# A change to a kernel

A Trainium2 kernel in raw Bass. Each change is traced through the code before it is run; then its result is given, and at the end why.

## The inputs

The reference program's inputs, by name, type and shape:

~~~text
L0_attn_a_x: float32 [2, 512, 256]
L0_attn_a_block_values: float32 [128, 64, 64, 16]
L0_attn_a_cols: int32 [128]
L0_attn_a_rows: int32 [128]
L0_attn_b_Wq: float32 [2048, 256]
L0_attn_b_Wk: float32 [512, 256]
L0_attn_b_Wv: float32 [512, 256]
L0_attn_b_Wo: float32 [256, 2048]
L0_attn_b_q_scale: float32 [128]
L0_attn_b_k_scale: float32 [128]
L0_ffn_gate_w: float32 [16, 256]
L0_ffn_w13: float32 [16, 352, 256]
L0_ffn_w2: float32 [16, 256, 176]
L0_ffn_sw13: float32 [704, 256]
L0_ffn_sw2: float32 [256, 352]
~~~

## The kernel

This version passes the check below. Parts that the changes do not touch are left out, as marked.

~~~python
from contextlib import ExitStack
import concourse.bass as bass
from concourse import mybir
F32 = mybir.dt.float32
F32R = mybir.dt.float32r
BF16 = mybir.dt.bfloat16
I32 = mybir.dt.int32
ALU = mybir.AluOpType
ACT = mybir.ActivationFunctionType
AX_X = mybir.AxisListType.X
P = 128
B, C, D = 2, 512, 256
NT = B * C // P
GC = C // P
KH = D // P
NBLK, BS, KS = 128, 64, 16
NCB = C // BS
NST = KS // 2
HO = BS // 2
XPITCH = 272
NE, EI, TOPK = 16, 176, 6
NRT = NE * EI // P
SI = 2 * EI
SHARED = (SI - 2 * P, P, P)
NSH = len(SHARED)
NTILE = NSH + NRT
HALF = B * C // 2
NH, NKV, HD = 16, 4, 128
REP = NH // NKV
NU = B * REP
NQ = C // P
POFF = [P * (j * (j + 1) // 2) for j in range(NQ + 1)]
TOFF = [P * sum(NQ - i for i in range(k)) for k in range(NQ + 1)]
LN_EPS = 1e-5
QK_EPS = 1e-6
MASKED = -1e30
def layernorm_engines(tag, ctx, nc, cm, pm, ps):
    sb = lambda n, s, d: ctx.enter_context(nc.sbuf_tensor(f"{tag}_{n}", s, d))
# ... lines 39 to 44 left out
    X = pm["X"]
# ... lines 46 to 63 left out
    def pool(g):
        g.wait_ge(s["var_ready"], 1)
        g.tensor_tensor(rstd[:], var_eps[:], pm["minus_half"][:, 0:NT], ALU.pow).then_inc(s["rstd_ready"], 1)
# ... lines 67 to 73 left out
    def scalar(a):
        for b in range(KH * 2):
            kh, half = b % KH, b // KH
            a.wait_ge(s["xt_ready"], b + 1)
            a.activation(xt_hi[:, kh, half * HALF:half * HALF + HALF], ps[b][:], ACT.Copy).then_inc(s["xt_hi_done"], 1)
    return xt_hi, xt_lo, s["xt_lo_done"], dict(vector=vector, pool=pool, tensor=tensor, scalar=scalar)
def conv_phase(nc, cm, pm, ps, ins, wconv):
    with ExitStack() as ctx:
        sb = lambda n, s, d: ctx.enter_context(nc.sbuf_tensor(f"cv_{n}", s, d))
# ... lines 83 to 93 left out
        ones = sb("ones", [P, 1], F32)
# ... lines 95 to 104 left out
        X = pm["X"]
        block = ctx.enter_context(nc.Block())
        BANKS = 4
        OB = HO // BANKS
        @block.sync
        def _(sp):
            sp.dma_start(colrow[:, 0:1], ins["cols"].rearrange("(n a) -> n a", a=1)).then_inc(s["cr_in"], 16)
            sp.dma_start(colrow[:, 1:2], ins["rows"].rearrange("(n a) -> n a", a=1)).then_inc(s["cr_in"], 16)
            for h in range(4):
                sp.dma_start(raw[h][:], wconv[h]).then_inc(raw_in[h], 16)
            with sp.Fori(1, NST // 2) as i:
                for h in range(4):
                    sp.wait_ge(s["summed"], i * 4 * BANKS + (h - 4 + 1) * BANKS)
                    sp.dma_start(raw[h][:], wconv[bass.ds(i * 4 + h, 1)].rearrange("a n f -> (a n) f"))\
                      .then_inc(raw_in[h], 16)
# ... lines 120 to 149 left out
        def _(g):
            g.iota(pair_iota[:], pattern=[[1, NCB * NCB]], base=0, channel_multiplier=0).then_inc(s["iota_done"], 1)
            g.memset(ones[:], 1.0).then_inc(s["const_done"], 1)
            g.memset(zeros[:], 0.0).then_inc(s["const_done"], 1)
            g.memset(pm["minus_half"][:], -0.5).then_inc(s["const_done"], 1)
            g.memset(pm["ident"][:], 0.0).then_inc(s["const_done"], 1)
            g.memset(pm["ident_b"][:], 0.0).then_inc(s["const_done"], 1)
            g.memset(pm["causal"][:], 0.0).then_inc(s["const_done"], 1)
            g.memset(xc_hi[:].bitcast(F32), 0.0).then_inc(s["pads_ready"], 1)
            g.memset(xc_lo[:].bitcast(F32), 0.0).then_inc(s["pads_ready"], 1)
            g.wait_ge(s["const_done"], 6)
            for m in (pm["ident"], pm["ident_b"]):
                g.affine_select(out=m[:], in_=m[:], compare_op=ALU.not_equal, fill=1.0, base=0,
                                pattern=[[-1, P]], channel_multiplier=1)
            g.affine_select(out=pm["causal"][:], in_=pm["causal"][:], compare_op=ALU.is_ge, fill=MASKED, base=0,
                            pattern=[[-1, P]], channel_multiplier=1)
            g.wait_ge(s["var_ready"], 1)
            g.tensor_tensor(rstd[:], var_eps[:], pm["minus_half"][:, 0:B * NCB], ALU.pow).then_inc(s["rstd_ready"], 1)
# ... lines 168 to 275 left out
def ffn_phase(nc, cm, pm, ps, ins, tag, out):
    with ExitStack() as ctx:
        sb = lambda n, s, d: ctx.enter_context(nc.sbuf_tensor(f"{tag}_{n}", s, d))
        xt_hi, xt_lo, xt_done, ln = layernorm_engines(tag, ctx, nc, cm, pm, ps)
        WC = KH * 2 * P
# ... lines 281 to 292 left out
        NEP = NE + 2
# ... lines 294 to 301 left out
        w_in = [cm(f"{tag}_w_in{i}") for i in range(2)]
        X = pm["X"]
        pg, pu, py = ps[0:2], ps[2:4], ps[4:8]
        block = ctx.enter_context(nc.Block())
        @block.sync
        def _(sp):
            sp.dma_start(gw[:], ins["gate_w"]).then_inc(s["gw_in"], 16)
            def load(m, slot, w13, w2, rows):
                sp.dma_start(wraw[slot][:, 0:KH * 2 * rows], w13).then_inc(w_in[slot], 16)
                sp.dma_start(wraw[slot][0:rows, WC:WC + D], w2).then_inc(w_in[slot], 16)
            r0 = 0
            for m, rows in enumerate(SHARED):
                if m >= 2:
                    sp.wait_ge(s["w2_lo_done"], m - 1)
                load(m, m % 2, ins[f"sw13_{m}"], ins["sw2"][r0:r0 + rows, :], rows)
                r0 += rows
            with sp.Fori(0, NRT // 2) as i:
                for u in range(2):
                    sp.wait_ge(s["w2_lo_done"], i * 2 + (NSH + u - 1))
                    load(None, (NSH + u) % 2, ins["w13"][bass.ds(i * 2 + u, 1)].rearrange("a p f -> (a p) f"),
                         ins["w2"][bass.ds(i * 2 + u, 1)].rearrange("a p f -> (a p) f"), P)
            if out is not None:
                for q in range(4):
                    sp.wait_ge(s["x_added"], q + 1)
                    b, g0 = divmod(2 * q, GC)
                    sp.dma_start(out[b].rearrange("(g p) t -> p g t", p=P)[:, g0:g0 + 2, :],
                                 X[:, 2 * q:2 * q + 2, :]).then_inc(s["out_done"], 16)
                sp.wait_ge(s["out_done"], 64)
        def weight_views(slot, rows):
            v13 = [x[slot][:, 0:KH * 2 * rows].rearrange("p (k g f) -> p k g f", k=KH, g=2) for x in (w_hi, w_lo)]
            v2 = [x[slot][0:rows, WC:WC + D] for x in (w_hi, w_lo)]
            return v13, v2
# ... lines 334 to 393 left out
            def scale(n, half):
                g.wait_ge(s["act_done"], n + 1)
                g.tensor_tensor(scaled[half][:], act[half][:], gate_rows[:, half * HALF:(half + 1) * HALF],
                                ALU.mult).then_inc(s["scaled_done"], 1)
# ... lines 398 to 423 left out
            def spread(x, n=NE):
                return x[:].unsqueeze(2).to_broadcast([P, NT, n])
# ... lines 426 to 498 left out
                v.tensor_tensor(dst, dst, py[q][:], ALU.add).then_inc(s["x_added"], 1)
# ... lines 500 to 561 left out
def attention_phase(nc, cm, pm, ps, ins):
    with ExitStack() as ctx:
        sb = lambda n, s, d: ctx.enter_context(nc.sbuf_tensor(f"at_{n}", s, d))
        xt_hi, xt_lo, xt_done, ln = layernorm_engines("at", ctx, nc, cm, pm, ps)
        GW = (REP + 2) * HD
        wraw = sb("wraw", [P, KH * GW], F32)
        wq_hi, wq_lo = sb("wq_hi", [P, KH, GW], F32R), sb("wq_lo", [P, KH, GW], F32R)
        oraw = sb("oraw", [P, REP * D], F32)
        wo_hi, wo_lo = sb("wo_hi", [P, REP, D], F32R), sb("wo_lo", [P, REP, D], F32R)
        scales, kq_scale = sb("scales", [P, 2], F32), sb("kq_scale", [P, 1], F32)
        ones = sb("ones", [P, 1], F32)
        ksum, ksum_eps, krs = sb("ksum", [P, NT], F32), sb("ksum_eps", [P, NT], F32), sb("krs", [P, NT], F32)
        ksq = sb("ksq", [P, NT, HD], F32)
        kn = sb("kn", [P, NT, HD], F32)
# ... lines 576 to 578 left out
        qsq = sb("qsq", [P, 2, C], F32)
        qsum, qrs = sb("qsum", [P, 2, NQ], F32), sb("qrs", [P, 2, NQ], F32)
        smax, sbias = sb("smax", [P, 2, NQ], F32), sb("sbias", [P, 2, NQ], F32)
        rsum, rrec = sb("rsum", [P, 2, NQ], F32), sb("rrec", [P, 2, NQ], F32)
        prob = sb("prob", [P, 2, POFF[NQ]], F32)
        pt_hi, pt_lo = sb("pt_hi", [P, 2, TOFF[NQ]], F32R), sb("pt_lo", [P, 2, TOFF[NQ]], F32R)
        ot_hi, ot_lo = sb("ot_hi", [P, NU, C], F32R), sb("ot_lo", [P, NU, C], F32R)
        s = {n: cm(f"at_{n}") for n in (
            "scale_in", "scale_ready", "ones_ready", "w_in", "o_in", "group_free", "wq_hi_done", "wq_lo_done",
            "wo_hi_done", "wo_lo_done", "kv_ready", "ksum_done", "ksum_eps_done", "krs_done", "kn_done", "kt_ready",
            "kt_hi_done", "kt_lo_done", "v_hi_done", "v_lo_done", "q_ready", "qsq_done", "qt_hi_done", "qt_lo_done",
            "qsum_ready", "qsum_done", "qrs_done", "s_ready", "max_done", "bias_done", "exp_done", "rec_done",
            "prob_done", "pt_ready", "pt_hi_done", "pt_lo_done", "o_ready", "ot_hi_done", "ot_lo_done", "y_ready",
            "x_added")}
        X = pm["X"]
        S_BANK = ((0, 0), (0, P), (1, 0), (2, 0))
        QSUM_COL = 3 * P
        Q_BANK, T_BANK, O_BANK, Y_BANK = 3, 4, 7, 4
        T_CUTS = (0, TOFF[1], TOFF[2], TOFF[4])
        block = ctx.enter_context(nc.Block())
        def steps_of(k):
            return (k if k < NU else None, k - 1 if 1 <= k <= NU else None, k - 2 if 2 <= k <= NU + 1 else None,
                    k + 1 if k + 1 < NU else None)
        @block.sync
        def _(sp):
            sp.dma_start(scales[:, 0:1], ins["q_scale"].rearrange("(d a) -> d a", a=1)).then_inc(s["scale_in"], 16)
            sp.dma_start(scales[:, 1:2], ins["k_scale"].rearrange("(d a) -> d a", a=1)).then_inc(s["scale_in"], 16)
            sp.dma_start(wraw[:], ins["wqkv"][0]).then_inc(s["w_in"], 16)
            sp.dma_start(oraw[:], ins["wo"][0]).then_inc(s["o_in"], 16)
            with sp.Fori(1, NKV) as g:
                sp.wait_ge(s["wq_lo_done"], g)
                sp.dma_start(wraw[:], ins["wqkv"][bass.ds(g, 1)].rearrange("a p f -> (a p) f")).then_inc(s["w_in"], 16)
                sp.wait_ge(s["wo_lo_done"], g)
                sp.dma_start(oraw[:], ins["wo"][bass.ds(g, 1)].rearrange("a p f -> (a p) f")).then_inc(s["o_in"], 16)
        @block.scalar
        def _(a):
            ln["scalar"](a)
            with a.Fori(0, NKV) as g:
                a.wait_ge(s["w_in"], g * 16 + 16)
                a.wait_ge(s["group_free"], g + 1)
                a.activation(wq_hi[:].rearrange("p k f -> p (k f)"), wraw[:], ACT.Copy).then_inc(s["wq_hi_done"], 1)
                a.wait_ge(s["o_in"], g * 16 + 16)
                a.activation(wo_hi[:].rearrange("p h d -> p (h d)"), oraw[:], ACT.Copy).then_inc(s["wo_hi_done"], 1)
                for q in range(4):
                    a.wait_ge(s["kv_ready"], g * 4 + (q + 1))
                    kv = ps[4 + q][:].rearrange("p (t f) -> p t f", t=2)
                    for j in range(2):
                        tt = 2 * q + j
                        a.activation(ksq[:, tt, :], kv[:, j, 0:HD], ACT.Square, accum_out=ksum[:, tt:tt + 1])\
                         .then_inc(s["ksum_done"], 1)
                    a.activation(v_hi[:, 2 * q:2 * q + 2, :], kv[:, :, HD:2 * HD], ACT.Copy).then_inc(s["v_hi_done"], 1)
                def query(u):
                    a.wait_ge(s["q_ready"], g * NU + (u + 1))
                    a.activation(qsq[:, u % 2, :], ps[Q_BANK][:], ACT.Square).then_inc(s["qsq_done"], 1)
                    a.activation(qt_hi[:, u % 2, :], ps[Q_BANK][:], ACT.Copy).then_inc(s["qt_hi_done"], 1)
                query(0)
                a.wait_ge(s["scale_ready"], 1)
                for b in range(B):
                    a.wait_ge(s["kt_ready"], g * B + (b + 1))
                    a.activation(kt_hi[:, b, :], ps[b][:], ACT.Copy, scale=kq_scale[:, 0:1]).then_inc(s["kt_hi_done"], 1)
                for k in range(NU + 2):
                    score, turn, value, ahead = steps_of(k)
                    if score is not None:
                        a.wait_ge(s["bias_done"], g * NU + (score + 1))
                        if score >= 2:
                            a.wait_ge(s["pt_ready"], g * 3 * NU + 3 * (score - 1))
                        for j in range(NQ):
                            bank, col = S_BANK[j]
                            n = P * (j + 1)
                            sl = score % 2
                            a.activation(prob[:, sl, POFF[j]:POFF[j + 1]], ps[bank][:, col:col + n], ACT.Exp,
                                         bias=sbias[:, sl, j:j + 1], scale=qrs[:, sl, j:j + 1],
                                         accum_out=rsum[:, sl, j:j + 1]).then_inc(s["exp_done"], 1)
                    if ahead is not None:
                        query(ahead)
                    if value is not None:
                        a.wait_ge(s["o_ready"], g * NU + (value + 1))
                        a.activation(ot_hi[:, value, :], ps[O_BANK][:], ACT.Copy).then_inc(s["ot_hi_done"], 1)
                    if turn is not None:
                        for c in range(3):
                            a.wait_ge(s["pt_ready"], g * 3 * NU + (3 * turn + c + 1))
                            n = T_CUTS[c + 1] - T_CUTS[c]
                            a.activation(pt_hi[:, turn % 2, T_CUTS[c]:T_CUTS[c + 1]], ps[T_BANK + c][:, 0:n], ACT.Copy)\
                             .then_inc(s["pt_hi_done"], 1)
        @block.gpsimd
        def _(p):
            p.memset(ones[:], 1.0).then_inc(s["ones_ready"], 1)
            ln["pool"](p)
            with p.Fori(0, NKV) as g:
                p.wait_ge(s["ksum_eps_done"], g + 1)
                p.tensor_tensor(krs[:], ksum_eps[:], pm["minus_half"][:, 0:NT], ALU.pow).then_inc(s["krs_done"], 1)
                for u in range(NU):
                    p.wait_ge(s["qsum_done"], g * NU + (u + 1))
                    p.tensor_tensor(qrs[:, u % 2, :], qsum[:, u % 2, :], pm["minus_half"][:, 0:NQ], ALU.pow)\
                     .then_inc(s["qrs_done"], 1)
                    if u == 0:
                        p.wait_ge(s["wo_hi_done"], g + 1)
                        p.tensor_tensor(wo_lo[:].rearrange("p h d -> p (h d)"), oraw[:],
                                        wo_hi[:].rearrange("p h d -> p (h d)").bitcast(F32), ALU.subtract)\
                         .then_inc(s["wo_lo_done"], 1)
        @block.vector
        def _(v):
            v.wait_ge(s["scale_in"], 32)
            v.tensor_tensor(kq_scale[:], scales[:, 0:1], scales[:, 1:2], ALU.mult).then_inc(s["scale_ready"], 1)
            ln["vector"](v)
            v.sem_inc(s["group_free"], 1)
            with v.Fori(0, NKV) as g:
                v.wait_ge(s["wq_hi_done"], g + 1)
                v.tensor_tensor(wq_lo[:].rearrange("p k f -> p (k f)"), wraw[:],
                                wq_hi[:].rearrange("p k f -> p (k f)").bitcast(F32), ALU.subtract)\
                 .then_inc(s["wq_lo_done"], 1)
                v.wait_ge(s["ksum_done"], g * NT + NT)
                v.tensor_scalar(ksum_eps[:], ksum[:], 1.0 / HD, QK_EPS, ALU.mult, ALU.add).then_inc(s["ksum_eps_done"], 1)
                for q in range(4):
                    v.wait_ge(s["v_hi_done"], g * 4 + (q + 1))
                    kv = ps[4 + q][:].rearrange("p (t f) -> p t f", t=2)
                    v.tensor_tensor(v_lo[:, 2 * q:2 * q + 2, :], kv[:, :, HD:2 * HD],
                                    v_hi[:, 2 * q:2 * q + 2, :].bitcast(F32), ALU.subtract).then_inc(s["v_lo_done"], 1)
                v.wait_ge(s["krs_done"], g + 1)
                for tt in range(NT):
                    kv = ps[4 + tt // 2][:].rearrange("p (t f) -> p t f", t=2)
                    v.tensor_scalar(kn[:, tt, :], kv[:, tt % 2, 0:HD], krs[:, tt:tt + 1], None, ALU.mult)\
                     .then_inc(s["kn_done"], 1)
                def query_low(u):
                    v.wait_ge(s["qt_hi_done"], g * NU + (u + 1))
                    v.tensor_tensor(qt_lo[:, u % 2, :], ps[Q_BANK][:], qt_hi[:, u % 2, :].bitcast(F32), ALU.subtract)\
                     .then_inc(s["qt_lo_done"], 1)
                def query_sum(u):
                    v.wait_ge(s["qsum_ready"], g * NU + (u + 1))
                    v.tensor_scalar(qsum[:, u % 2, :], ps[1][:, QSUM_COL:QSUM_COL + NQ], HD * QK_EPS, None, ALU.add)\
                     .then_inc(s["qsum_done"], 1)
                query_low(0)
                for b in range(B):
                    v.wait_ge(s["kt_hi_done"], g * B + (b + 1))
                    v.scalar_tensor_tensor(out=kt_lo[:, b, :], in0=ps[b][:], scalar=kq_scale[:, 0:1],
                                           in1=kt_hi[:, b, :].bitcast(F32), op0=ALU.mult, op1=ALU.subtract)\
                     .then_inc(s["kt_lo_done"], 1)
                query_sum(0)
                for k in range(NU + 2):
                    score, turn, value, ahead = steps_of(k)
                    if score is not None:
                        sl = score % 2
                        v.wait_ge(s["s_ready"], g * NU + (score + 1))
                        for j in range(NQ):
                            bank, col = S_BANK[j]
                            v.tensor_reduce(smax[:, sl, j:j + 1], ps[bank][:, col:col + P * (j + 1)], AX_X, ALU.max)\
                             .then_inc(s["max_done"], 1)
                        v.wait_ge(s["max_done"], g * NU * NQ + NQ * (score + 1))
                        v.wait_ge(s["qrs_done"], g * NU + (score + 1))
                        v.scalar_tensor_tensor(out=sbias[:, sl, :], in0=smax[:, sl, :], scalar=-1.0,
                                               in1=qrs[:, sl, :], op0=ALU.mult, op1=ALU.mult)\
                         .then_inc(s["bias_done"], 1)
                    if ahead is not None:
                        query_low(ahead)
                    if value is not None:
                        v.wait_ge(s["ot_hi_done"], g * NU + (value + 1))
                        v.tensor_tensor(ot_lo[:, value, :], ps[O_BANK][:], ot_hi[:, value, :].bitcast(F32),
                                        ALU.subtract).then_inc(s["ot_lo_done"], 1)
                    if ahead is not None:
                        query_sum(ahead)
                    if score is not None:
                        sl = score % 2
                        v.wait_ge(s["exp_done"], g * NU * NQ + NQ * (score + 1))
                        v.reciprocal(rrec[:, sl, :], rsum[:, sl, :]).then_inc(s["rec_done"], 1)
                        v.wait_ge(s["rec_done"], g * NU + (score + 1))
                        for j in range(NQ):
                            pj = prob[:, sl, POFF[j]:POFF[j + 1]]
                            v.tensor_scalar(pj, pj, rrec[:, sl, j:j + 1], None, ALU.mult).then_inc(s["prob_done"], 1)
                    if turn is not None:
                        for c in range(3):
                            v.wait_ge(s["pt_hi_done"], g * 3 * NU + (3 * turn + c + 1))
                            n = T_CUTS[c + 1] - T_CUTS[c]
                            dst = slice(T_CUTS[c], T_CUTS[c + 1])
                            v.tensor_tensor(pt_lo[:, turn % 2, dst], ps[T_BANK + c][:, 0:n],
                                            pt_hi[:, turn % 2, dst].bitcast(F32), ALU.subtract)\
                             .then_inc(s["pt_lo_done"], 1)
                for q in range(4):
                    v.wait_ge(s["y_ready"], g * 4 + (q + 1))
                    dst = X[:, 2 * q:2 * q + 2, :].rearrange("p t d -> p (t d)")
                    v.tensor_tensor(dst, dst, ps[Y_BANK + q][:], ALU.add).then_inc(s["x_added"], 1)
                v.wait_ge(s["x_added"], g * 4 + 4)
                v.sem_inc(s["group_free"], 1)
        @block.tensor
        def _(t):
            ln["tensor"](t)
            t.wait_ge(xt_done, 4)
            t.wait_ge(s["ones_ready"], 1)
            def triple(dst, lhs, rhs, start, stop):
                (lh, ll), (rh, rl) = lhs, rhs
                for q, (l, r) in enumerate(((lh, rh), (ll, rh), (lh, rl))):
                    m = t.matmul(dst, l, r, start=start and q == 0, stop=stop and q == 2)
                return m
            with t.Fori(0, NKV) as g:
                t.wait_ge(s["wq_lo_done"], g + 1)
                t.wait_ge(s["group_free"], g + 1)
                for q in range(4):
                    for j in range(2):
                        tok = slice((2 * q + j) * P, (2 * q + j + 1) * P)
                        for k in range(KH):
                            m = triple(ps[4 + q][:, j * 2 * HD:(j + 1) * 2 * HD],
                                       (xt_hi[:, k, tok], xt_lo[:, k, tok]),
                                       (wq_hi[:, k, REP * HD:GW], wq_lo[:, k, REP * HD:GW]), k == 0, k == KH - 1)
                    m.then_inc(s["kv_ready"], 1)
                def query(u):
                    b, h = divmod(u, REP)
                    if u >= 1:
                        t.wait_ge(s["qt_lo_done"], g * NU + u)
                    tok = slice(b * C, (b + 1) * C)
                    col = slice(h * HD, (h + 1) * HD)
                    for k in range(KH):
                        m = triple(ps[Q_BANK][:], (wq_hi[:, k, col], wq_lo[:, k, col]),
                                   (xt_hi[:, k, tok], xt_lo[:, k, tok]), k == 0, k == KH - 1)
                    m.then_inc(s["q_ready"], 1)
                def query_sum(u):
                    t.wait_ge(s["qsq_done"], g * NU + (u + 1))
                    if u >= 1:
                        t.wait_ge(s["exp_done"], g * NU * NQ + NQ * u)
                    for j in range(NQ):
                        m = t.matmul(ps[1][:, QSUM_COL + j:QSUM_COL + j + 1], qsq[:, u % 2, j * P:(j + 1) * P],
                                     ones[:, 0:1], start=True, stop=True)
                    m.then_inc(s["qsum_ready"], 1)
                def scores(u):
                    b, sl = u // REP, u % 2
                    t.wait_ge(s["qt_lo_done"], g * NU + (u + 1))
                    if u >= 1:
                        t.wait_ge(s["exp_done"], g * NU * NQ + NQ * u)
                    t.wait_ge(s["qsum_done"], g * NU + (u + 1))
                    for j in range(NQ):
                        bank, col = S_BANK[j]
                        q = slice(j * P, (j + 1) * P)
                        n = P * (j + 1)
                        triple(ps[bank][:, col:col + n], (qt_hi[:, sl, q], qt_lo[:, sl, q]),
                               (kt_hi[:, b, 0:n], kt_lo[:, b, 0:n]), True, False)
                        m = t.matmul(ps[bank][:, col + n - P:col + n], pm["ident_b"][:], pm["causal"][:],
                                     start=False, stop=True)
                    m.then_inc(s["s_ready"], 1)
                def transposes(u):
                    sl = u % 2
                    t.wait_ge(s["prob_done"], g * NU * NQ + NQ * (u + 1))
                    if u >= 1:
                        t.wait_ge(s["pt_lo_done"], g * 3 * NU + 3 * u)
                    for i in range(NQ):
                        bank = T_BANK + min(i, 2)
                        base = TOFF[i] - T_CUTS[min(i, 2)]
                        for j in range(i, NQ):
                            c = base + (j - i) * P
                            p0 = POFF[j] + i * P
                            m = t.transpose(ps[bank][:, c:c + P], prob[:, sl, p0:p0 + P], pm["ident"][:])
                        if i != 2:
                            m.then_inc(s["pt_ready"], 1)
                def values(u):
                    b, sl = u // REP, u % 2
                    t.wait_ge(s["pt_lo_done"], g * 3 * NU + 3 * (u + 1))
                    t.wait_ge(s["v_lo_done"], g * 4 + 4)
                    if u >= 1:
                        t.wait_ge(s["ot_lo_done"], g * NU + u)
                    for i in range(NQ):
                        src = slice(TOFF[i], TOFF[i + 1])
                        m = triple(ps[O_BANK][:, i * P:C], (v_hi[:, b * NQ + i, :], v_lo[:, b * NQ + i, :]),
                                   (pt_hi[:, sl, src], pt_lo[:, sl, src]), i == 0, i == NQ - 1)
                    m.then_inc(s["o_ready"], 1)
                query(0)
                t.wait_ge(s["kn_done"], g * NT + NT)
                for b in range(B):
                    for j in range(NQ):
                        m = t.transpose(ps[b][:, j * P:(j + 1) * P], kn[:, b * NQ + j, :], pm["ident"][:])
                    m.then_inc(s["kt_ready"], 1)
                t.wait_ge(s["qsq_done"], g * NU + 1)
                t.wait_ge(s["kt_lo_done"], g * B + B)
                for j in range(NQ):
                    m = t.matmul(ps[1][:, QSUM_COL + j:QSUM_COL + j + 1], qsq[:, 0, j * P:(j + 1) * P],
                                 ones[:, 0:1], start=True, stop=True)
                m.then_inc(s["qsum_ready"], 1)
                for k in range(NU + 2):
                    score, turn, value, ahead = steps_of(k)
                    if score is not None:
                        scores(score)
                    if value is not None:
                        values(value)
                    if ahead is not None:
                        query(ahead)
                    if turn is not None:
                        transposes(turn)
                    if ahead is not None:
                        query_sum(ahead)
                t.wait_ge(s["ot_lo_done"], g * NU + NU)
                t.wait_ge(s["wo_lo_done"], g + 1)
                for q in range(4):
                    for j in range(2):
                        tt = 2 * q + j
                        b, g0 = divmod(tt, NQ)
                        tok = slice(g0 * P, (g0 + 1) * P)
                        for h in range(REP):
                            m = triple(ps[Y_BANK + q][:, j * D:(j + 1) * D],
                                       (ot_hi[:, b * REP + h, tok], ot_lo[:, b * REP + h, tok]),
                                       (wo_hi[:, h, :], wo_lo[:, h, :]), h == 0, h == REP - 1)
                    m.then_inc(s["y_ready"], 1)
def build(nc, ins, out):
    with ExitStack() as ctx:
        cm = lambda n: ctx.enter_context(nc.semaphore(n))
        sb = lambda n, s, d: ctx.enter_context(nc.sbuf_tensor(n, s, d))
        ps = [ctx.enter_context(nc.psum_tensor(f"bank{i}", [P, 512], F32)) for i in range(8)]
        pm = {
            "X": sb("X", [P, NT, D], F32),
            "ident": sb("ident", [P, P], F32),
            "ident_b": sb("ident_b", [P, P], BF16),
            "causal": sb("causal", [P, P], BF16),
            "minus_half": sb("minus_half", [P, B * NCB], F32),
        }
        conv_phase(nc, cm, pm, ps, ins, ins["wconv"])
        ffn_phase(nc, cm, pm, ps, ins, "f1", None)
        attention_phase(nc, cm, pm, ps, ins)
        ffn_phase(nc, cm, pm, ps, ins, "f2", out)
def kernel(**inputs):
# ... lines 893 to 922 left out
    for name, value in layouts.items():
        value = np.ascontiguousarray(value)
        arrays[f"in_{name}"] = value
        ins[name] = nc.dram_tensor(f"in_{name}", value.shape, mybir.dt.from_np(value.dtype), kind="ExternalInput").ap()
    out = nc.dram_tensor("out", (B, C, D), F32, kind="ExternalOutput").ap()
# ... lines 928 to 930 left out
~~~

## The check

Each version is built for the chip and then run in the instruction-level simulator with its race detector on. The run must end, and the outputs must be finite and agree with the reference within bounds. A version can fail by a data race, a semaphore race, a deadlock, NaN or inf, wrong values, a read of memory that it has not written, or a refusal by the build. The simulator fills memory that was never written with NaN and refuses most reads of bytes that still belong to an earlier tile. The race detector takes semaphore waits and drains, with what follows from them, as order. Queue order serves between TensorE's matmuls and transposes, except in the row-tile case below; on another engine it does not order a compute instruction's write after an earlier compute instruction's read, whatever the distance. It also counts as data races, when nothing orders them, two engines on one PSUM bank and 32-partition quadrant, reads included; two matmuls from different row tiles of one tiling mode into one bank and quadrant; and two Pool instructions in which different Q7 cores both read or both write the same 16 partitions, the cores being counted from each operand's start partition. A wait on an engine's compute instruction covers its earlier compute instructions. Most reads of SBUF or PSUM bytes last written under another tensor's name are refused, padding included.

## Change 1, to the kernel above

~~~diff
--- before.py
+++ after.py
@@ -584,12 +584,11 @@
         pt_hi, pt_lo = sb("pt_hi", [P, 2, TOFF[NQ]], F32R), sb("pt_lo", [P, 2, TOFF[NQ]], F32R)
         ot_hi, ot_lo = sb("ot_hi", [P, NU, C], F32R), sb("ot_lo", [P, NU, C], F32R)
         s = {n: cm(f"at_{n}") for n in (
-            "scale_in", "scale_ready", "ones_ready", "w_in", "o_in", "group_free", "wq_hi_done", "wq_lo_done",
+            "scale_in", "scale_ready", "ones_ready", "w_in", "o_in", "acc_free", "wq_hi_done", "wq_lo_done",
             "wo_hi_done", "wo_lo_done", "kv_ready", "ksum_done", "ksum_eps_done", "krs_done", "kn_done", "kt_ready",
             "kt_hi_done", "kt_lo_done", "v_hi_done", "v_lo_done", "q_ready", "qsq_done", "qt_hi_done", "qt_lo_done",
             "qsum_ready", "qsum_done", "qrs_done", "s_ready", "max_done", "bias_done", "exp_done", "rec_done",
-            "prob_done", "pt_ready", "pt_hi_done", "pt_lo_done", "o_ready", "ot_hi_done", "ot_lo_done", "y_ready",
-            "x_added")}
+            "prob_done", "pt_ready", "pt_hi_done", "pt_lo_done", "o_ready", "ot_hi_done", "ot_lo_done", "y_ready")}
         X = pm["X"]
         S_BANK = ((0, 0), (0, P), (1, 0), (2, 0))
         QSUM_COL = 3 * P
@@ -597,7 +596,7 @@
         T_CUTS = (0, TOFF[1], TOFF[2], TOFF[4])
         block = ctx.enter_context(nc.Block())
         def steps_of(k):
-            return (k if k < NU else None, k - 1 if 1 <= k <= NU else None, k - 2 if 2 <= k <= NU + 1 else None,
+            return (k if k < NU else None, k - 1 if 1 <= k <= NU else None, k - 2 if 2 <= k <= NU else None,
                     k + 1 if k + 1 < NU else None)
         @block.sync
         def _(sp):
@@ -612,43 +611,49 @@
                 sp.dma_start(oraw[:], ins["wo"][bass.ds(g, 1)].rearrange("a p f -> (a p) f")).then_inc(s["o_in"], 16)
         @block.scalar
         def _(a):
-            ln["scalar"](a)
-            with a.Fori(0, NKV) as g:
+            def round_weights(g, reuse):
                 a.wait_ge(s["w_in"], g * 16 + 16)
-                a.wait_ge(s["group_free"], g + 1)
+                if reuse:
+                    a.wait_ge(s["q_ready"], g * NU)
                 a.activation(wq_hi[:].rearrange("p k f -> p (k f)"), wraw[:], ACT.Copy).then_inc(s["wq_hi_done"], 1)
-                a.wait_ge(s["o_in"], g * 16 + 16)
-                a.activation(wo_hi[:].rearrange("p h d -> p (h d)"), oraw[:], ACT.Copy).then_inc(s["wo_hi_done"], 1)
+            def square_keys(g):
                 for q in range(4):
                     a.wait_ge(s["kv_ready"], g * 4 + (q + 1))
-                    kv = ps[4 + q][:].rearrange("p (t f) -> p t f", t=2)
+                    kv = ps[q][:].rearrange("p (t f) -> p t f", t=2)
                     for j in range(2):
                         tt = 2 * q + j
                         a.activation(ksq[:, tt, :], kv[:, j, 0:HD], ACT.Square, accum_out=ksum[:, tt:tt + 1])\
                          .then_inc(s["ksum_done"], 1)
+            def round_values(g):
+                for q in range(4):
+                    kv = ps[q][:].rearrange("p (t f) -> p t f", t=2)
                     a.activation(v_hi[:, 2 * q:2 * q + 2, :], kv[:, :, HD:2 * HD], ACT.Copy).then_inc(s["v_hi_done"], 1)
+            def group(g, last):
                 def query(u):
                     a.wait_ge(s["q_ready"], g * NU + (u + 1))
                     a.activation(qsq[:, u % 2, :], ps[Q_BANK][:], ACT.Square).then_inc(s["qsq_done"], 1)
                     a.activation(qt_hi[:, u % 2, :], ps[Q_BANK][:], ACT.Copy).then_inc(s["qt_hi_done"], 1)
                 query(0)
-                a.wait_ge(s["scale_ready"], 1)
                 for b in range(B):
                     a.wait_ge(s["kt_ready"], g * B + (b + 1))
                     a.activation(kt_hi[:, b, :], ps[b][:], ACT.Copy, scale=kq_scale[:, 0:1]).then_inc(s["kt_hi_done"], 1)
-                for k in range(NU + 2):
+                for k in range(NU + 1):
                     score, turn, value, ahead = steps_of(k)
                     if score is not None:
-                        a.wait_ge(s["bias_done"], g * NU + (score + 1))
-                        if score >= 2:
-                            a.wait_ge(s["pt_ready"], g * 3 * NU + 3 * (score - 1))
-                        for j in range(NQ):
+                        sl = score % 2
+                        for j in reversed(range(NQ)):
+                            if j % 2:
+                                a.wait_ge(s["bias_done"], g * 2 * NU + (2 * score + (NQ - j + 1) // 2))
                             bank, col = S_BANK[j]
                             n = P * (j + 1)
-                            sl = score % 2
                             a.activation(prob[:, sl, POFF[j]:POFF[j + 1]], ps[bank][:, col:col + n], ACT.Exp,
                                          bias=sbias[:, sl, j:j + 1], scale=qrs[:, sl, j:j + 1],
                                          accum_out=rsum[:, sl, j:j + 1]).then_inc(s["exp_done"], 1)
+                    if k == 1:
+                        a.wait_ge(s["o_in"], g * 16 + 16)
+                        a.wait_ge(s["acc_free"], g * 4 + 4)
+                        a.activation(wo_hi[:].rearrange("p h d -> p (h d)"), oraw[:], ACT.Copy)\
+                         .then_inc(s["wo_hi_done"], 1)
                     if ahead is not None:
                         query(ahead)
                     if value is not None:
@@ -660,45 +665,69 @@
                             n = T_CUTS[c + 1] - T_CUTS[c]
                             a.activation(pt_hi[:, turn % 2, T_CUTS[c]:T_CUTS[c + 1]], ps[T_BANK + c][:, 0:n], ACT.Copy)\
                              .then_inc(s["pt_hi_done"], 1)
+                    if k == NU - 1 and not last:
+                        round_weights(g + 1, True)
+                if not last:
+                    square_keys(g + 1)
+                a.wait_ge(s["o_ready"], g * NU + NU)
+                a.activation(ot_hi[:, NU - 1, :], ps[O_BANK][:], ACT.Copy).then_inc(s["ot_hi_done"], 1)
+                if not last:
+                    round_values(g + 1)
+            ln["scalar"](a)
+            round_weights(0, False)
+            square_keys(0)
+            round_values(0)
+            a.wait_ge(s["scale_ready"], 1)
+            with a.Fori(0, NKV - 1) as g:
+                group(g, False)
+            group(NKV - 1, True)
         @block.gpsimd
         def _(p):
             p.memset(ones[:], 1.0).then_inc(s["ones_ready"], 1)
             ln["pool"](p)
-            with p.Fori(0, NKV) as g:
+            def key_factors(g):
                 p.wait_ge(s["ksum_eps_done"], g + 1)
                 p.tensor_tensor(krs[:], ksum_eps[:], pm["minus_half"][:, 0:NT], ALU.pow).then_inc(s["krs_done"], 1)
+            def group(g, last):
                 for u in range(NU):
                     p.wait_ge(s["qsum_done"], g * NU + (u + 1))
                     p.tensor_tensor(qrs[:, u % 2, :], qsum[:, u % 2, :], pm["minus_half"][:, 0:NQ], ALU.pow)\
                      .then_inc(s["qrs_done"], 1)
-                    if u == 0:
+                    if u == 2:
                         p.wait_ge(s["wo_hi_done"], g + 1)
                         p.tensor_tensor(wo_lo[:].rearrange("p h d -> p (h d)"), oraw[:],
                                         wo_hi[:].rearrange("p h d -> p (h d)").bitcast(F32), ALU.subtract)\
                          .then_inc(s["wo_lo_done"], 1)
+                if not last:
+                    key_factors(g + 1)
+            key_factors(0)
+            with p.Fori(0, NKV - 1) as g:
+                group(g, False)
+            group(NKV - 1, True)
         @block.vector
         def _(v):
-            v.wait_ge(s["scale_in"], 32)
-            v.tensor_tensor(kq_scale[:], scales[:, 0:1], scales[:, 1:2], ALU.mult).then_inc(s["scale_ready"], 1)
-            ln["vector"](v)
-            v.sem_inc(s["group_free"], 1)
-            with v.Fori(0, NKV) as g:
+            def low_weights(g):
                 v.wait_ge(s["wq_hi_done"], g + 1)
                 v.tensor_tensor(wq_lo[:].rearrange("p k f -> p (k f)"), wraw[:],
                                 wq_hi[:].rearrange("p k f -> p (k f)").bitcast(F32), ALU.subtract)\
                  .then_inc(s["wq_lo_done"], 1)
+            def key_sums(g):
                 v.wait_ge(s["ksum_done"], g * NT + NT)
-                v.tensor_scalar(ksum_eps[:], ksum[:], 1.0 / HD, QK_EPS, ALU.mult, ALU.add).then_inc(s["ksum_eps_done"], 1)
+                v.tensor_scalar(ksum_eps[:], ksum[:], 1.0 / HD, QK_EPS, ALU.mult, ALU.add)\
+                 .then_inc(s["ksum_eps_done"], 1)
+            def keys_and_values(g):
+                v.wait_ge(s["krs_done"], g + 1)
+                for tt in range(NT):
+                    if tt % 2 == 0:
+                        v.wait_ge(s["v_hi_done"], g * 4 + (tt // 2 + 1))
+                    kv = ps[tt // 2][:].rearrange("p (t f) -> p t f", t=2)
+                    v.tensor_scalar(kn[:, tt, :], kv[:, tt % 2, 0:HD], krs[:, tt:tt + 1], None, ALU.mult)\
+                     .then_inc(s["kn_done"], 1)
                 for q in range(4):
-                    v.wait_ge(s["v_hi_done"], g * 4 + (q + 1))
-                    kv = ps[4 + q][:].rearrange("p (t f) -> p t f", t=2)
+                    kv = ps[q][:].rearrange("p (t f) -> p t f", t=2)
                     v.tensor_tensor(v_lo[:, 2 * q:2 * q + 2, :], kv[:, :, HD:2 * HD],
                                     v_hi[:, 2 * q:2 * q + 2, :].bitcast(F32), ALU.subtract).then_inc(s["v_lo_done"], 1)
-                v.wait_ge(s["krs_done"], g + 1)
-                for tt in range(NT):
-                    kv = ps[4 + tt // 2][:].rearrange("p (t f) -> p t f", t=2)
-                    v.tensor_scalar(kn[:, tt, :], kv[:, tt % 2, 0:HD], krs[:, tt:tt + 1], None, ALU.mult)\
-                     .then_inc(s["kn_done"], 1)
+            def group(g, last):
                 def query_low(u):
                     v.wait_ge(s["qt_hi_done"], g * NU + (u + 1))
                     v.tensor_tensor(qt_lo[:, u % 2, :], ps[Q_BANK][:], qt_hi[:, u % 2, :].bitcast(F32), ALU.subtract)\
@@ -707,6 +736,18 @@
                     v.wait_ge(s["qsum_ready"], g * NU + (u + 1))
                     v.tensor_scalar(qsum[:, u % 2, :], ps[1][:, QSUM_COL:QSUM_COL + NQ], HD * QK_EPS, None, ALU.add)\
                      .then_inc(s["qsum_done"], 1)
+                def output_low(u):
+                    v.wait_ge(s["ot_hi_done"], g * NU + (u + 1))
+                    v.tensor_tensor(ot_lo[:, u, :], ps[O_BANK][:], ot_hi[:, u, :].bitcast(F32),
+                                    ALU.subtract).then_inc(s["ot_lo_done"], 1)
+                def transposed_low(u):
+                    for c in range(3):
+                        v.wait_ge(s["pt_hi_done"], g * 3 * NU + (3 * u + c + 1))
+                        n = T_CUTS[c + 1] - T_CUTS[c]
+                        dst = slice(T_CUTS[c], T_CUTS[c + 1])
+                        v.tensor_tensor(pt_lo[:, u % 2, dst], ps[T_BANK + c][:, 0:n],
+                                        pt_hi[:, u % 2, dst].bitcast(F32), ALU.subtract)\
+                         .then_inc(s["pt_lo_done"], 1)
                 query_low(0)
                 for b in range(B):
                     v.wait_ge(s["kt_hi_done"], g * B + (b + 1))
@@ -714,50 +755,61 @@
                                            in1=kt_hi[:, b, :].bitcast(F32), op0=ALU.mult, op1=ALU.subtract)\
                      .then_inc(s["kt_lo_done"], 1)
                 query_sum(0)
-                for k in range(NU + 2):
+                for k in range(NU + 1):
                     score, turn, value, ahead = steps_of(k)
                     if score is not None:
                         sl = score % 2
-                        v.wait_ge(s["s_ready"], g * NU + (score + 1))
-                        for j in range(NQ):
+                        for j in reversed(range(NQ)):
                             bank, col = S_BANK[j]
+                            v.wait_ge(s["s_ready"], g * NU * NQ + (NQ * score + (NQ if j < 2 else NQ - j)))
                             v.tensor_reduce(smax[:, sl, j:j + 1], ps[bank][:, col:col + P * (j + 1)], AX_X, ALU.max)\
                              .then_inc(s["max_done"], 1)
-                        v.wait_ge(s["max_done"], g * NU * NQ + NQ * (score + 1))
-                        v.wait_ge(s["qrs_done"], g * NU + (score + 1))
-                        v.scalar_tensor_tensor(out=sbias[:, sl, :], in0=smax[:, sl, :], scalar=-1.0,
-                                               in1=qrs[:, sl, :], op0=ALU.mult, op1=ALU.mult)\
-                         .then_inc(s["bias_done"], 1)
-                    if ahead is not None:
-                        query_low(ahead)
+                            if j == NQ - 1:
+                                v.wait_ge(s["qrs_done"], g * NU + (score + 1))
+                            if j % 2 == 0:
+                                v.wait_ge(s["max_done"], g * NU * NQ + (NQ * score + NQ - j))
+                                v.scalar_tensor_tensor(out=sbias[:, sl, j:j + 2], in0=smax[:, sl, j:j + 2],
+                                                       scalar=-1.0, in1=qrs[:, sl, j:j + 2], op0=ALU.mult,
+                                                       op1=ALU.mult).then_inc(s["bias_done"], 1)
                     if value is not None:
-                        v.wait_ge(s["ot_hi_done"], g * NU + (value + 1))
-                        v.tensor_tensor(ot_lo[:, value, :], ps[O_BANK][:], ot_hi[:, value, :].bitcast(F32),
-                                        ALU.subtract).then_inc(s["ot_lo_done"], 1)
-                    if ahead is not None:
-                        query_sum(ahead)
+                        transposed_low(value)
                     if score is not None:
-                        sl = score % 2
                         v.wait_ge(s["exp_done"], g * NU * NQ + NQ * (score + 1))
                         v.reciprocal(rrec[:, sl, :], rsum[:, sl, :]).then_inc(s["rec_done"], 1)
                         v.wait_ge(s["rec_done"], g * NU + (score + 1))
                         for j in range(NQ):
                             pj = prob[:, sl, POFF[j]:POFF[j + 1]]
                             v.tensor_scalar(pj, pj, rrec[:, sl, j:j + 1], None, ALU.mult).then_inc(s["prob_done"], 1)
-                    if turn is not None:
-                        for c in range(3):
-                            v.wait_ge(s["pt_hi_done"], g * 3 * NU + (3 * turn + c + 1))
-                            n = T_CUTS[c + 1] - T_CUTS[c]
-                            dst = slice(T_CUTS[c], T_CUTS[c + 1])
-                            v.tensor_tensor(pt_lo[:, turn % 2, dst], ps[T_BANK + c][:, 0:n],
-                                            pt_hi[:, turn % 2, dst].bitcast(F32), ALU.subtract)\
-                             .then_inc(s["pt_lo_done"], 1)
+                    if ahead is not None:
+                        query_low(ahead)
+                    if value is not None:
+                        output_low(value)
+                    if ahead is not None:
+                        query_sum(ahead)
+                    if k == NU - 1 and not last:
+                        low_weights(g + 1)
+                transposed_low(NU - 1)
+                if not last:
+                    key_sums(g + 1)
+                output_low(NU - 1)
+                if not last:
+                    keys_and_values(g + 1)
                 for q in range(4):
                     v.wait_ge(s["y_ready"], g * 4 + (q + 1))
                     dst = X[:, 2 * q:2 * q + 2, :].rearrange("p t d -> p (t d)")
-                    v.tensor_tensor(dst, dst, ps[Y_BANK + q][:], ALU.add).then_inc(s["x_added"], 1)
-                v.wait_ge(s["x_added"], g * 4 + 4)
-                v.sem_inc(s["group_free"], 1)
+                    v.tensor_tensor(dst, dst, ps[Y_BANK + q][:], ALU.add).then_inc(s["acc_free"], 1)
+            v.wait_ge(s["scale_in"], 32)
+            v.tensor_tensor(kq_scale[:], scales[:, 0:1], scales[:, 1:2], ALU.mult).then_inc(s["scale_ready"], 1)
+            ln["vector"](v)
+            v.sem_inc(s["acc_free"], 4)
+            low_weights(0)
+            key_sums(0)
+            keys_and_values(0)
+            with v.Fori(0, NKV - 1) as g:
+                v.wait_ge(s["acc_free"], g * 4 + 4)
+                group(g, False)
+            v.wait_ge(s["acc_free"], 4 * NKV)
+            group(NKV - 1, True)
         @block.tensor
         def _(t):
             ln["tensor"](t)
@@ -768,17 +820,21 @@
                 for q, (l, r) in enumerate(((lh, rh), (ll, rh), (lh, rl))):
                     m = t.matmul(dst, l, r, start=start and q == 0, stop=stop and q == 2)
                 return m
-            with t.Fori(0, NKV) as g:
+            def keys_and_values(g, reuse):
                 t.wait_ge(s["wq_lo_done"], g + 1)
-                t.wait_ge(s["group_free"], g + 1)
+                if reuse:
+                    t.wait_ge(s["exp_done"], g * NU * NQ)
+                    t.wait_ge(s["qt_lo_done"], g * NU)
+                    t.wait_ge(s["qsum_done"], g * NU)
                 for q in range(4):
                     for j in range(2):
                         tok = slice((2 * q + j) * P, (2 * q + j + 1) * P)
                         for k in range(KH):
-                            m = triple(ps[4 + q][:, j * 2 * HD:(j + 1) * 2 * HD],
+                            m = triple(ps[q][:, j * 2 * HD:(j + 1) * 2 * HD],
                                        (xt_hi[:, k, tok], xt_lo[:, k, tok]),
                                        (wq_hi[:, k, REP * HD:GW], wq_lo[:, k, REP * HD:GW]), k == 0, k == KH - 1)
                     m.then_inc(s["kv_ready"], 1)
+            def group(g, last):
                 def query(u):
                     b, h = divmod(u, REP)
                     if u >= 1:
@@ -792,7 +848,7 @@
                 def query_sum(u):
                     t.wait_ge(s["qsq_done"], g * NU + (u + 1))
                     if u >= 1:
-                        t.wait_ge(s["exp_done"], g * NU * NQ + NQ * u)
+                        t.wait_ge(s["exp_done"], g * NU * NQ + (NQ * (u - 1) + 2))
                     for j in range(NQ):
                         m = t.matmul(ps[1][:, QSUM_COL + j:QSUM_COL + j + 1], qsq[:, u % 2, j * P:(j + 1) * P],
                                      ones[:, 0:1], start=True, stop=True)
@@ -800,25 +856,26 @@
                 def scores(u):
                     b, sl = u // REP, u % 2
                     t.wait_ge(s["qt_lo_done"], g * NU + (u + 1))
-                    if u >= 1:
-                        t.wait_ge(s["exp_done"], g * NU * NQ + NQ * u)
-                    t.wait_ge(s["qsum_done"], g * NU + (u + 1))
-                    for j in range(NQ):
+                    for j in reversed(range(NQ)):
                         bank, col = S_BANK[j]
+                        if u >= 1 and j >= 1:
+                            done = NQ * (u - 1) + (NQ if j == 1 else NQ - j)
+                            t.wait_ge(s["exp_done"], g * NU * NQ + done)
+                        if j == 2:
+                            t.wait_ge(s["qsum_done"], g * NU + (u + 1))
                         q = slice(j * P, (j + 1) * P)
                         n = P * (j + 1)
                         triple(ps[bank][:, col:col + n], (qt_hi[:, sl, q], qt_lo[:, sl, q]),
                                (kt_hi[:, b, 0:n], kt_lo[:, b, 0:n]), True, False)
-                        m = t.matmul(ps[bank][:, col + n - P:col + n], pm["ident_b"][:], pm["causal"][:],
-                                     start=False, stop=True)
-                    m.then_inc(s["s_ready"], 1)
+                        t.matmul(ps[bank][:, col + n - P:col + n], pm["ident_b"][:], pm["causal"][:],
+                                 start=False, stop=True).then_inc(s["s_ready"], 1)
                 def transposes(u):
                     sl = u % 2
                     t.wait_ge(s["prob_done"], g * NU * NQ + NQ * (u + 1))
-                    if u >= 1:
-                        t.wait_ge(s["pt_lo_done"], g * 3 * NU + 3 * u)
                     for i in range(NQ):
                         bank = T_BANK + min(i, 2)
+                        if u >= 1 and i < 3:
+                            t.wait_ge(s["pt_lo_done"], g * 3 * NU + (3 * (u - 1) + i + 1))
                         base = TOFF[i] - T_CUTS[min(i, 2)]
                         for j in range(i, NQ):
                             c = base + (j - i) * P
@@ -828,51 +885,60 @@
                             m.then_inc(s["pt_ready"], 1)
                 def values(u):
                     b, sl = u // REP, u % 2
-                    t.wait_ge(s["pt_lo_done"], g * 3 * NU + 3 * (u + 1))
-                    t.wait_ge(s["v_lo_done"], g * 4 + 4)
                     if u >= 1:
                         t.wait_ge(s["ot_lo_done"], g * NU + u)
                     for i in range(NQ):
+                        if i < 3:
+                            t.wait_ge(s["pt_lo_done"], g * 3 * NU + (3 * u + i + 1))
                         src = slice(TOFF[i], TOFF[i + 1])
                         m = triple(ps[O_BANK][:, i * P:C], (v_hi[:, b * NQ + i, :], v_lo[:, b * NQ + i, :]),
                                    (pt_hi[:, sl, src], pt_lo[:, sl, src]), i == 0, i == NQ - 1)
                     m.then_inc(s["o_ready"], 1)
+                t.wait_ge(s["kn_done"], g * NT + NT)
+                t.wait_ge(s["v_lo_done"], g * 4 + 4)
                 query(0)
-                t.wait_ge(s["kn_done"], g * NT + NT)
                 for b in range(B):
                     for j in range(NQ):
                         m = t.transpose(ps[b][:, j * P:(j + 1) * P], kn[:, b * NQ + j, :], pm["ident"][:])
                     m.then_inc(s["kt_ready"], 1)
-                t.wait_ge(s["qsq_done"], g * NU + 1)
                 t.wait_ge(s["kt_lo_done"], g * B + B)
-                for j in range(NQ):
-                    m = t.matmul(ps[1][:, QSUM_COL + j:QSUM_COL + j + 1], qsq[:, 0, j * P:(j + 1) * P],
-                                 ones[:, 0:1], start=True, stop=True)
-                m.then_inc(s["qsum_ready"], 1)
-                for k in range(NU + 2):
+                query_sum(0)
+                for k in range(NU + 1):
                     score, turn, value, ahead = steps_of(k)
                     if score is not None:
                         scores(score)
+                    if ahead is not None:
+                        query(ahead)
+                    if k == 1:
+                        t.wait_ge(s["acc_free"], g * 4 + 4)
                     if value is not None:
                         values(value)
-                    if ahead is not None:
-                        query(ahead)
                     if turn is not None:
                         transposes(turn)
                     if ahead is not None:
                         query_sum(ahead)
-                t.wait_ge(s["ot_lo_done"], g * NU + NU)
+                if not last:
+                    keys_and_values(g + 1, True)
+                values(NU - 1)
                 t.wait_ge(s["wo_lo_done"], g + 1)
                 for q in range(4):
+                    b, j0 = divmod(2 * q, NQ)
+                    t.wait_ge(s["ot_lo_done"], g * NU + (REP * (b + 1)))
+                    if q == 0:
+                        t.wait_ge(s["pt_lo_done"], g * 3 * NU + 3 * NU)
+                    if q == 3:
+                        t.wait_ge(s["ot_lo_done"], g * NU + NU)
                     for j in range(2):
-                        tt = 2 * q + j
-                        b, g0 = divmod(tt, NQ)
-                        tok = slice(g0 * P, (g0 + 1) * P)
+                        tok = slice((j0 + j) * P, (j0 + j + 1) * P)
                         for h in range(REP):
                             m = triple(ps[Y_BANK + q][:, j * D:(j + 1) * D],
                                        (ot_hi[:, b * REP + h, tok], ot_lo[:, b * REP + h, tok]),
                                        (wo_hi[:, h, :], wo_lo[:, h, :]), h == 0, h == REP - 1)
                     m.then_inc(s["y_ready"], 1)
+            keys_and_values(0, False)
+            with t.Fori(0, NKV - 1) as g:
+                group(g, False)
+            group(NKV - 1, True)
 def build(nc, ins, out):
     with ExitStack() as ctx:
         cm = lambda n: ctx.enter_context(nc.semaphore(n))
~~~

### Trace

1. Hunks in order.
- Semaphores: `group_free` becomes `acc_free`; `x_added` goes.
- `steps_of`: value now ends at k=NU, so the loops run k=0..8 and unit 7's value product moves after the loop.
- Scalar: `round_weights`, `square_keys` and `round_values` are split out. K/V now sits in banks 0..3 instead of 4..7. Exps run j=3..0 with two `bias_done` steps. The `pt_ready` wait before exp is removed and `wo_hi` moves to k==1.
- Pool: `wo_lo` moves to u==2, and `key_factors(g + 1)` comes after the units.
- Vector: bias is computed in halves and `transposed_low`, now called with `value` instead of `turn`, comes earlier in the loop body. Next-group weights, sums, keys and values are prefetched. Y adds increment `acc_free`.
- Tensor: `s_ready` rises four per unit. Waits become finer, K/V of g+1 is issued before `values(NU - 1)`, and the last group is peeled.

2. Score counts. Tensor issues j=3,2,1,0 with one `s_ready` each. Vector waits at unit 0 for 1 (j=3, bank 2), 2 (j=2, bank 1), then 4 for j=1 and j=0, both in bank 0. Does a reduce of bank 0 meet the j=0 matmul in it? `NQ if j < 2` asks for 4, so both are finished. The last unit of group 3 asks for 3*32+28+4=128, which equals the total issued. The j=0 `start=True` clears bank 0's written bits only after j=1's group ended, and clearing leaves data alone, as the Trainium skill's PSUM page says.

3. Bias halves. After j=2, vector waits `max_done` NQ*score+2 and writes `sbias[2:4]`; after j=0 it waits +4 and writes `[0:2]`. Scalar waits at j=3 for 2*score+1 and at j=1 for 2*score+2. Exp of bank 2 or 1 therefore follows the reduces there, and exp of bank 0 follows both of its reduces. No two readers share a bank. `qrs_done` score+1 is waited before the first half.

4. Score refill. For u=1, j=3 waits `exp_done` 1, j=2 waits 2, j=1 waits 4, and j=0 follows j=1. Exps finish in the same reversed order, so the banks match. Bank 1 also holds the query sums: `query_sum(u)` waits NQ*(u-1)+2 (exps j=3 and j=2 done), and j=2 of the scores waits `qsum_done` u+1. Bank 1 is never touched by two engines at once.

5. Does the removed `pt_ready` wait let exp(2) overwrite `prob` slot 0 while `transposes(0)` reads it? Tensor order is k=1: transposes(0), then k=2: scores(2). `bias_done` of unit 2 follows `s_ready` of unit 2, and a wait on a tensor instruction covers its earlier ones. The in-place multiply of unit 0 is earlier on vector and covered by the same `bias_done`. For group g+1, transposes(6) and (7) precede scores(0).

6. Same-engine reuse on vector needs a wait or an explicit drain, since by the check queue order there does not order a compute instruction's write after an earlier compute instruction's read.
- `smax` of u against bias of u-2: the `exp_done` wait of u-2 implies both biases.
- `rrec` of u against the multiplies of u-2: `transposed_low(u-2)` waits `pt_hi_done`, which follows `prob_done`, and now stands before the reciprocal.
- At the group edge, `transposed_low(6)` runs at k=8 and `transposed_low(7)` after the loop.
- `sbias` of u is written after exp of u-2 was waited.

7. `qrs[u % 2]` on Pool: is it still read by exp(u-2)? Pool waits `qsum_done` of u, an instruction vector issues after its full `exp_done` wait for u-1. `qsum` itself is rewritten only after the `qrs_done` waits. Nothing is left open there.

8. Transpose banks. `transposes(u)` waits 3*(u-1)+i+1 for i=0,1,2; i=3 shares bank 6 with i=2. `pt_lo` chunk c is made after `pt_hi` chunk c, so bank 4+i is free of both readers. `values(u)` waits 3u+1, +2, +3; columns 896..1280 lie in chunk 2, so i=3 is covered. `pt_hi`/`pt_lo` slots of u are rewritten after `pt_ready` of u, which tensor issues after values(u-1).

9. Is there a cycle at k=2? Tensor: scores(2), query(3), values(0) wanting `pt_lo` of 0. Vector: bias(2), then `transposed_low(0)` wanting `pt_hi` of 0, which scalar made at the end of k=1 from transposes(0). Then exps(2), multiplies, `query_low(3)`, `output_low(0)` and `query_sum(3)` follow. Tensor's transposes(1) wants `pt_lo` of 0 and `prob_done` of 1, both present. Each wait points backward.

10. Tail of group 0.
- Scalar at k=7 waits `w_in` 32 and `q_ready` 8 and writes `wq_hi`; query(7) ran at k=6. Vector then makes `wq_lo`. The load was issued on `wq_lo_done` 1, so it does not depend on this.
- At k=8 values(6), transposes(7), `pt_hi(7)` and `output_low(6)` run.
- Tensor K/V for g+1 waits `wq_lo_done` 2, `exp_done` 32, `qt_lo_done` 8, `qsum_done` 8: banks 0..3 have no reader left.
- values(7) wants `pt_lo` 24, from `transposed_low(7)`, ahead of `key_sums(1)`; scalar's `square_keys(1)` wants only `kv_ready`. No cycle appears.

11. Does `round_values(1)` overwrite `v_hi` under values(7)? It follows the wait `o_ready` 8, on values(7) itself. `v_lo` follows `ot_hi_done` 8, and `kn` is long since transposed. In `keys_and_values`, vector reads bank tt//2 after `v_hi_done` tt//2+1, scalar's last access to that bank.

12. Next group's start: tensor waits `kn_done` and `v_lo_done` in full before query(0) writes bank 3 and the transposes write banks 0 and 1. `query_sum(0)` follows `kt_lo_done`. Prefetched K/V is consumed before reuse.

13. Output product. q=0 waits `ot_lo_done` 4 and `pt_lo_done` 24 (banks 4..6 free); q=2 and q=3 wait 8, so bank 7 is free. Tokens are (j0+j)*P with b,j0 = (0,0),(0,2),(1,0),(1,2), the same mapping as before. `wo_hi` at k==1 waits `acc_free` g*4+4, after the old Y adds; `wo_lo` follows `wo_hi_done`. Tensor's k==1 wait precedes transposes(0) into bank 4 and values(0).

14. `acc_free`: vector adds 4 first, then four per group: 4, 8, 12, 16. Waits ask g*4+4, and 16 before the peeled group. Only vector increments it, and it waits for each level before the next group, so no wait can be met by a different increment. The wait also orders X's read-modify-write across groups.

15. First trip: tensor waits `xt_done` 4 before banks 0..3. The layer normalization body is partly unseen; its scalar part reads banks 0..3, and those are what `xt_lo_done` follows up. `scale_ready` precedes kt. `wq_hi` is fresh at the first rounding.

16. Does dropping the last `x_added` wait expose X to the second ffn? Each phase is its own `nc.Block()`; the block's end and the layer normalization's vector lines are not printed. The adds are the last vector work, so this edge rests on the block boundary and remains the one uncertainty.

17. Weighing: every new overlap has a printed closing line. The riskiest new access is K/V of g+1 written into banks 0..3 during unit 7, closed by `t.wait_ge(s["exp_done"], g * NU * NQ)` with the `qt_lo_done` and `qsum_done` waits. A pass is forecast, with the end-of-phase X edge as the remaining doubt.

Verdict before the run: it passes the check (chance of passing: 86 in 100).

### Result

The version passed the check.

## Why change 1 passed

A near version failed with a data race:

~~~text
PsumBankConflict: PSUM bank conflict (core 0): DVE READ(bank0) and the earlier Activation READ(bank0) both use PSUM bank 0, partitions 0-31, and nothing orders them: the earlier instruction is Activation instruction #243 and engine DVE is only synchronized with Activation instructions through #242.
Prior Instruction I-2399 : ACT Activation out=[dt.float32r@at_v_hi_set:[[1024, 128], [1, 256]]] in=[dt.float32@bank0_set+128:[[512, 128], [256, 2], [1, 128]], 0, 1, 0] func=ActivationFunctionType.Copy  update:S[at_v_hi_done]++1
[cut]
~~~

From that version to this one:

~~~diff
--- before.py
+++ after.py
@@ -719,9 +719,10 @@
                 v.wait_ge(s["krs_done"], g + 1)
                 for tt in range(NT):
+                    if tt % 2 == 0:
+                        v.wait_ge(s["v_hi_done"], g * 4 + (tt // 2 + 1))
                     kv = ps[tt // 2][:].rearrange("p (t f) -> p t f", t=2)
                     v.tensor_scalar(kn[:, tt, :], kv[:, tt % 2, 0:HD], krs[:, tt:tt + 1], None, ALU.mult)\
                      .then_inc(s["kn_done"], 1)
                 for q in range(4):
-                    v.wait_ge(s["v_hi_done"], g * 4 + (q + 1))
                     kv = ps[q][:].rearrange("p (t f) -> p t f", t=2)
                     v.tensor_tensor(v_lo[:, 2 * q:2 * q + 2, :], kv[:, :, HD:2 * HD],
@@ -761,5 +762,5 @@
                         for j in reversed(range(NQ)):
                             bank, col = S_BANK[j]
-                            v.wait_ge(s["s_ready"], g * NU * NQ + (NQ * score + NQ - j))
+                            v.wait_ge(s["s_ready"], g * NU * NQ + (NQ * score + (NQ if j < 2 else NQ - j)))
                             v.tensor_reduce(smax[:, sl, j:j + 1], ps[bank][:, col:col + P * (j + 1)], AX_X, ALU.max)\
                              .then_inc(s["max_done"], 1)
~~~

The easiest place to break is bank sharing where work was split finer. In `keys_and_values` vector scales the keys from `ps[tt // 2]` while scalar's `round_values` copies the values out of the same bank. `krs_done` follows all eight squares, which stand before the `v_hi` copies in scalar's order, so it does not cover those copies. The line that does is `v.wait_ge(s["v_hi_done"], g * 4 + (tt // 2 + 1))` before each pair of `kn` scalings.

The near version waited for `v_hi_done` only in the later `v_lo` loop. Its message names the Activation copy into `at_v_hi` from bank 0, #243, with DVE synchronized only through #242, likely the last square. The DVE reader is cut off; it is likely the `kn` scaling of tile 0.

The second differing line has the same character: with `NQ * score + NQ - j`, the reduce at j=1 waited for 3, while the j=0 matmuls still wrote bank 0. Now j=1 waits for 4. The message does not show that conflict.

The deciding rule, two engines on one bank and quadrant with reads included, is in the check and in the Trainium skill's PSUM page, which measured ScalarE-read against VectorE-read as an error.

The trace in hindsight. The forecast was right. Step 11 decided it, closing the keys and values reads with `v_hi_done` tt//2+1; step 2 closed bank 0 for the reduces. Both are the places the near version got wrong. Step 17 ranked another access, the prefetch into banks 0..3, as riskiest; its waits, 32, 8 and 8 for group 1, recount correctly. Step 15 on the layer normalization and step 16 on the edge between phases rested on left-out lines; the pass settles both for the checker, though not for the chip.

To carry over. When a wait is moved or reads of a shared PSUM bank are split finer, check for each read that the wait covers the other engine's last access to that bank, reads included, and not merely the data the read needs.
